# Multi-head attention with coherence gating, a field term and output projection

A Trainium2 kernel in raw Bass, and a series of changes to it. Each change is traced through the code, then its result is given.

The kernel runs 128 steps over four batches; each step scores 128 keys against 512 queries for two heads, and every engine follows its own program inside one block. TensorE first computes score tiles into `smax_all`, VectorE reduces them to negated row maxima and transposes those, and the sync queue copies them into row `MAX_ROW` of `stack`. TensorE then recomputes the scores with that row as an extra contraction row, so that the shift is part of the product. ScalarE and VectorE evacuate PSUM, GpSimd splits operands and prepares values, and small jobs share the `job_ps` banks. All order between engines and DMAs comes from explicit semaphores, most of whose counts follow the step, tile, pair and batch numbers.

## The inputs

The reference program's inputs, by name, type and shape:

~~~text
x: float32 [4, 512, 256]
cond_256: float32 [4, 64]
L0_cond_Wqkv: float32 [768, 256]
L0_cond_bqkv: float32 [768]
L0_cond_Wout: float32 [256, 256]
L0_cond_bout: float32 [256]
L0_cond_Wc1: float32 [256, 320]
L0_cond_bc1: float32 [256]
L0_cond_Wc2: float32 [16, 256]
L0_cond_bc2: float32 [16]
L0_cond_We1: float32 [256, 64]
L0_cond_be1: float32 [256]
L0_cond_We2: float32 [256, 256]
L0_cond_be2: float32 [256]
L0_cond_ln_g: float32 [256]
L0_cond_ln_b: float32 [256]
L1_cond_q_right: float32 [4, 64]
L1_cond_spectral_gate: float32 [1, 1, 1, 64]
~~~

## The kernel

This version passes the check below. Parts that the changes do not touch are left out, as marked.

~~~python
from contextlib import ExitStack
import concourse.bass as bass
from concourse import mybir
ALU = mybir.AluOpType
ACT = mybir.ActivationFunctionType
AX_X = mybir.AxisListType.X
F32 = mybir.dt.float32
F32R = mybir.dt.float32r
P = 128
B, S, E = 4, 512, 256
H, HD, CD = 16, 16, 64
KT = E // P
IT = S // P
HG = 4
G = H // HG
GF = HG * HD
VW = 32
FI = 0.3 * 0.7
COH_EPS = 1e-8
LN_EPS = 1e-5
SCALE = float(HD) ** -0.5
TERMS = 3
MAX_ROW = TERMS * HD
HALF = P // 2
PAIRS = H // 2
K_LO, Q_LO = 0, 2
PER = G * IT * 2
GS = IT * 2
STEPS = B * PER
RING = 6
SMAX = 3
def pair_of(s):
    b, r = divmod(s, PER)
    return b, r // GS, s % IT, r % GS // IT
def step_of(b, g, j, pp):
    return PER * b + GS * g + IT * pp + j
def av_step(n):
    return GS * (n // IT) + IT + 1 + n % IT
AHEAD = 6
FIRST_TILES = (2, 0, 0, 1, 1, 2, 1, 2, 1, 1, 2, 1, 2, 2, 0)
LEAD = AHEAD + sum(FIRST_TILES) - len(FIRST_TILES)
GP = 2
TURN = 32
MAX_PARTS = 16 * (P // TURN)
BP = G * GP
WARM = 4
FIRST, MIDDLE, LAST = range(3)
TILE_PLACES = {0: (FIRST, LAST), 5: (FIRST, LAST), 6: (MIDDLE,), 7: (FIRST, LAST), 8: (LAST,), 10: (FIRST, LAST),
               11: (LAST,), 12: (MIDDLE, LAST), 13: (MIDDLE, LAST)}
def smax_at(s):
    if s < len(FIRST_TILES):
        u = AHEAD + sum(FIRST_TILES[:s])
        return range(u, u + FIRST_TILES[s])
    return range(s + LEAD, min(s + LEAD + 1, STEPS))
def smax_of(u):
    b, r = divmod(u, PER)
    return b, r // GS, r % GS // IT, r % IT
JOB_STEP = {"q0": 1 - PER, "k0": 4 - PER, "q1": 9 - PER, "k1": 12 - PER, "v0": 17 - PER, "v1": 20 - PER,
# ... lines 59 to 61 left out
JOB_STEP_OF = {0: {"q0": -4, "k0": -3, "q1": -2, "k1": -1, "cond": -1, "v0": 0, "v1": 1, "coh0": 2,
# ... lines 63 to 68 left out
FIRST_JOBS = ("v0", "v1", "coh0", "coh1")
RANK = ["cond", "z", "zT", "field", "tokens0", "tokens1", "tokens2", "tokens3", "back0", "back1",
        "field_pre", "amap0", "amap1", "field_pair", "field_logits", "out0", "out1", "out2", "out3",
        "q0", "k0", "q1", "k1", "v0", "v1", "coh0", "coh1"]
BANK_OF = {("cond", 0): 2, ("k0", 0): 1, ("k1", 0): 1, ("v1", 0): 2, ("coh1", 0): 1,
# ... lines 74 to 82 left out
JOB_AT = job_steps()
def job_rank(job):
    return JOB_AT[job], job[0] not in FIRST_JOBS or job[1] > 0, RANK.index(job[0])
JOB_ORDER = sorted(JOB_AT, key=job_rank)
LAST_OUT = STEPS - GS + 1
LAST_OUT_STEPS = {LAST_OUT + i: i for i in range(IT)}
WIDE = STEPS - LEAD + 2
def job_bank(job):
    name = job[0].rstrip("01234567")
    return BANK_OF.get(job, {"tokens": 2, "back": 1, "out": 1, "zT": 1}.get(name, 0))
def job_banks():
    bank, before, last = {}, {}, {0: None, 1: None, 2: None}
    for job in JOB_ORDER:
        k = job_bank(job)
        bank[job], before[job], last[k] = k, last[k], job
    return bank, before, last[1]
JOB_BANK, JOB_BEFORE, LAST_IN_1 = job_banks()
X_HIGH = {7: [(1, 0)], 8: [(1, 1)], **{PER * (b - 2) + 14 + 4 * k: [(b, k)] for b in range(2, B) for k in range(KT)}}
def filled_before(job):
    return sum(JOB_BANK[other] == JOB_BANK[job] for other in JOB_ORDER[:JOB_ORDER.index(job)])
def st_pair(s):
    return 1 if s >= WIDE and (s - WIDE) % 2 else 0
def st_before(s):
    return s - 2 if s >= WIDE + 1 else s - 1
ROW_BV, ROW_BOUT, ROW_END = 0, 256, 512
# ... lines 108 to 110 left out
LEFT = [[(1, 0), (-1, 1), (-1, 2), (-1, 3)], [(1, 1), (1, 0), (-1, 3), (1, 2)],
        [(1, 2), (1, 3), (1, 0), (-1, 1)], [(1, 3), (-1, 2), (1, 1), (1, 0)]]
RIGHT = [[(1, 0), (1, 1), (1, 2), (1, 3)], [(-1, 1), (1, 0), (-1, 3), (1, 2)],
         [(-1, 2), (1, 3), (1, 0), (-1, 1)], [(-1, 3), (-1, 2), (1, 1), (1, 0)]]
def wait(eng, sem, value):
    if value > 0:
        eng.wait_ge(sem, value)
def build(nc, x, xT, wqkT, wvcT, wdir, wc2T, we2T, woutT, w64, rows, frows, cols, pe_table, identity, ones, out):
    with ExitStack() as ctx:
        def sb(name, shape, dt=F32):
            return ctx.enter_context(nc.sbuf_tensor(name, shape, dt))
        def sem(name):
            return ctx.enter_context(nc.semaphore(name))
# ... lines 124 to 128 left out
        wf = sb("wf", [P, KT, E])
        wc2 = sb("wc2", [P, KT, VW])
        c64 = sb("c64", [CD, W64_END])
        row = sb("row", [P, ROW_END])
# ... lines 133 to 148 left out
        coh = sb("coh", [P, IT, H])
        maxima = sb("maxima", [P, 4, TURN])
        max_rows = sb("max_rows", [P, 2, TURN])
        warm = sb("warm", [P, E])
        probs = sb("probs", [P, RING, 2, S])
# ... lines 154 to 183 left out
        def rows_of(b, n):
            if (b, n) == (0, 1):
                return second_f, second_hi, second_lo
            return qk_f[:, :, :], qk_hi[:, :, :], qk_lo[:, :, :]
        w_dir = y[:, 0].rearrange("p i e -> p (i e)").rearrange("p (n a k m) -> p n a k m", n=2, a=2, k=KT)
        smax_all = ctx.enter_context(nc.psum_tensor("smax_ps", [P, SMAX, S], F32))
        st_all = ctx.enter_context(nc.psum_tensor("st_ps", [P, 2, S], F32))
        o_ps = ctx.enter_context(nc.psum_tensor("o_ps", [P, S], F32))
        job_ps = [ctx.enter_context(nc.psum_tensor(f"job_ps{i}", [P, S], F32)) for i in range(2)] + [o_ps]
        def st_banks(s):
            return smax_all[:, 1:3] if st_pair(s) else st_all[:, :, :]
        def direct_bank(pp, side):
            return ((st_all[:, 0], st_all[:, 1]), (o_ps[:, :], st_all[:, 0]))[pp][side]
        def last_out_bank(i):
            return smax_all[:, 0] if i < 2 else job_ps[1][:, :]
        scratch = nc.dram_tensor("qk_scratch", (2, 2, TERMS, P, S), F32, kind="Internal").ap()
        fa_rows = nc.dram_tensor("fa_rows", (B, S), F32, kind="Internal").ap()
        ones_copy = nc.dram_tensor("ones_copy", (1, (PAIRS - GP) * S), F32, kind="Internal").ap()
        ld_col, ld_wqk, ld_wvc, ld_w64, ld_row = map(
            sem, ("ld_col", "ld_wqk", "ld_wvc", "ld_w64", "ld_row"))
        ld_frow = sem("ld_frow")
        ld_we2, ld_wc2, ld_ident, ld_pe, ld_wo = map(sem, ("ld_we2", "ld_wc2", "ld_ident", "ld_pe", "ld_wo"))
        ld_ones = sem("ld_ones")
        ld_wdir = [sem(f"ld_wdir{pp}") for pp in range(2)]
# ... lines 208 to 214 left out
        stack_loaded = [sem(f"stack_loaded{g}") for g in range(G)]
        ones_filled, warm_set, maxima_set = sem("ones_filled"), sem("warm_set"), sem("maxima_set")
        smax_filled, smax_reduced = sem("smax_filled"), sem("smax_reduced")
        max_rows_done, max_loaded = sem("max_rows_done"), sem("max_loaded")
        st_filled, exp_done, av_done, o_raw_done = map(sem, ("st_filled", "exp_done", "av_done", "o_raw_done"))
        v_new_done, v_ready, v_blank = sem("v_new_done"), sem("v_ready"), sem("v_blank")
        v_pairs_done, v_sum_done = sem("v_pairs_done"), sem("v_sum_done")
        h_ready, zs_done, ez_done, coh_done = map(sem, ("h_ready", "zs_done", "ez_done", "coh_done"))
        last_out_filled = sem("last_out_filled")
        norm_step, fvec_done, oT_ready = sem("norm_step"), sem("fvec_done"), sem("oT_ready")
        y_done, out_ready = sem("y_done"), sem("out_ready")
        out_stored = [sem(f"out_stored{n}") for n in range(2)]
        pool_step = sem("pool_step")
        map_spread, amap_done, wf_done = sem("map_spread"), sem("amap_done"), sem("wf_done")
        hE_done, fld_done, fpair_done, frecip_done = map(sem, ("hE_done", "fld_done", "fpair_done", "frecip_done"))
        fdev_done, fsq_done = sem("fdev_done"), sem("fsq_done")
        fpairT_done, fmax_done, fexp_done, fatt_done = map(
            sem, ("fpairT_done", "fmax_done", "fexp_done", "fatt_done"))
        fa_written, fa_loaded = sem("fa_written"), sem("fa_loaded")
        QK = ("q0", "k0", "q1", "k1")
        def read_out(job, b):
            n = int(job[-1]) if job[-1].isdigit() else 0
            if job in QK:
                return qk_f_done, 4 * b + QK.index(job) + 1
            return {
                "v": (v_new_done, 2 * b + n + 1), "zT": (ez_done, b + 1), "field": (fvec_done, b + 1),
                "coh": (h_ready, KT * b + n + 1), "z": (zs_done, b + 1),
                "tokens": (norm_step, 3 * (G * b + n) + 3), "back": (oT_ready, KT * b + n + 1),
                "out": (out_ready, IT * b + n + 1), "cond": (hE_done, 4), "field_pre": (fld_done, 1),
                "amap": (amap_done, n + 1), "field_pair": (fpairT_done, 1), "field_logits": (fexp_done, 1),
            }[job.rstrip("01234567")]
        def job_due(job, b, s):
            return JOB_AT.get((job, b)) == s
        def filled(eng, job, b):
            eng.wait_ge(job_filled[JOB_BANK[job, b]], filled_before((job, b)) + 1)
            return job_ps[JOB_BANK[job, b]]
        def maxima_to_stack(eng, p):
            for k in range(P // TURN):
                dst = stack[MAX_ROW::HALF, 0, p % BP, :].bitcast(F32).rearrange("a (i k q) -> a i k q", i=IT, q=TURN)
                eng.dma_start(dst[:, :, k, :], max_rows[k * TURN:k * TURN + 2 * IT, p % 2, :]).then_inc(max_loaded, 16)
        block = ctx.enter_context(nc.Block())
        @block.sync
        def _(sp):
            sp.dma_start(w_dir[:, 0], wdir[0]).then_inc(ld_wdir[0], 16)
            sp.dma_start(col[:, :], cols).then_inc(ld_col, 16)
            sp.dma_start(w_dir[:, 1], wdir[1]).then_inc(ld_wdir[1], 16)
            sp.dma_start(ident[:, :], identity).then_inc(ld_ident, 16)
            sp.dma_start(ones_copy, ones).then_inc(ld_ones, 16)
            sp.dma_start(w_raw[:, :, 2 * E:4 * E],
                         wvcT.rearrange("(k p) n -> p k n", p=P)).then_inc(ld_wvc, 16)
            sp.dma_start(c64[:, :], w64).then_inc(ld_w64, 16)
            sp.dma_start(wc2[:, :, :], wc2T.rearrange("(k p) n -> p k n", p=P)).then_inc(ld_wc2, 16)
            sp.dma_start(row[:, :], rows.to_broadcast([P, ROW_END])).then_inc(ld_row, 16)
            sp.wait_ge(ld_ones, 16)
            for a in range(2):
                at = a * HALF + MAX_ROW
                sp.dma_start(stack[at:at + 1, 1, GP:PAIRS].bitcast(F32),
                             ones_copy.rearrange("o (n s) -> o n s", s=S)).then_inc(ones_filled, 16)
            def load_x(b):
                wait(sp, x_lo_done, b)
                if b == 1:
                    sp.wait_ge(dir_filled, 4)
                sp.dma_start(x_raw[:, :, :],
                             xT.rearrange("(k p) (b s) -> b p k s", p=P, b=B)[b]).then_inc(ld_x, 16)
            def load_tokens(b):
                wait(sp, y_done, b)
                sp.dma_start(x_tok[:, :, :], x.rearrange("b (i p) e -> b p i e", p=P)[b]).then_inc(ld_tok, 16)
            def write_hi(b, n, side):
                if b:
                    for g in (2 * n, 2 * n + 1):
                        wait(sp, stack_loaded[g], 32 * (b if g else b - 1))
                sp.wait_ge(qk_hi_done, 4 * b + 2 * n + side + 1)
                dst = scratch[n, side].rearrange("t p s -> p t s")
                dst = dst[:, 1:3] if side else dst[:, 0:2]
                sp.dma_start(dst, rows_of(b, n)[1][:, side].bitcast(F32).unsqueeze(1).to_broadcast([P, 2, S])
                             ).then_inc(qk_written, 16)
            def write_lo(b, n, side):
                sp.wait_ge(qk_lo_done, 4 * b + 2 * n + side + 1)
                sp.dma_start(scratch[n, side, K_LO if side else Q_LO],
                             rows_of(b, n)[2][:, side].bitcast(F32)).then_inc(qk_written, 16)
            def read_stack(b, g):
                wait(sp, st_filled, 2 * (PER * (b - 1) + GS * (g + 1)) if b else 0)
                sp.wait_ge(qk_written, 64 * (2 * b + g // 2 + 1))
                for a in range(2):
                    first = g % 2 * HG + 2 * a
                    src = scratch[g // 2].rearrange("a t (r h) s -> (t r) a h s", h=P // HD)
                    sp.dma_start(stack[a * HALF:a * HALF + MAX_ROW, :, 2 * g:2 * g + 2, :].bitcast(F32),
                                 src[:, :, first:first + 2, :]).then_inc(stack_loaded[g], 16)
            def load_maxima(p):
                sp.wait_ge(max_rows_done, p + 1)
                wait(sp, max_loaded, MAX_PARTS * p)
                wait(sp, st_filled, 2 * IT * (p - BP + 1))
                maxima_to_stack(sp, p)
            def load_field(b):
                wait(sp, oT_ready, KT * b)
                sp.dma_start(fa_now[:, :], fa_rows[b:b + 1].to_broadcast([P, S])).then_inc(fa_loaded, 16)
            def store(b, half):
                sp.wait_ge(out_ready, IT * b + 2 * half + 2)
                dst = out.rearrange("b (i p) e -> b p i e", p=P)[b]
                sp.dma_start(dst[:, 2 * half:2 * half + 2, :],
                             y[:, b % 2, 2 * half:2 * half + 2, :]).then_inc(out_stored[b % 2], 16)
            write_hi(0, 0, 0)
            write_lo(0, 0, 0)
            write_hi(0, 0, 1)
            load_maxima(0)
            write_lo(0, 0, 1)
            read_stack(0, 1)
            for side in range(2):
                write_hi(0, 1, side)
                write_lo(0, 1, side)
            load_maxima(1)
            sp.wait_ge(max_loaded, MAX_PARTS * 2)
            read_stack(0, 2)
            load_x(1)
            sp.dma_start(we2[:, :, :], we2T.rearrange("(k p) n -> p k n", p=P)).then_inc(ld_we2, 16)
            sp.dma_start(frow[:, :], frows.to_broadcast([B, FROW_END])).then_inc(ld_frow, 16)
            load_maxima(2)
            read_stack(0, 3)
            sp.dma_start(wo[:, :, :], woutT.rearrange("(k p) n -> p k n", p=P)).then_inc(ld_wo, 16)
            sp.dma_start(pe_tab[:, :], pe_table).then_inc(ld_pe, 16)
            load_maxima(3)
            load_tokens(0)
            load_maxima(4)
            load_x(2)
            write_hi(1, 0, 0)
            write_lo(1, 0, 0)
            write_hi(1, 0, 1)
            write_lo(1, 0, 1)
            load_maxima(5)
            read_stack(1, 0)
            read_stack(1, 1)
            load_maxima(6)
            write_hi(1, 1, 0)
            write_lo(1, 1, 0)
            write_hi(1, 1, 1)
            write_lo(1, 1, 1)
            load_maxima(7)
            read_stack(1, 2)
            load_maxima(8)
            sp.wait_ge(fatt_done, 1)
            sp.dma_start(fa_rows, fexp[:, :]).then_inc(fa_written, 16)
            sp.wait_ge(fa_written, 16)
            load_field(0)
            for b in range(1, B):
                more = b < B - 1
                load_maxima(BP * b + 1)
                read_stack(b, 3)
                if b + 2 < B:
                    load_x(b + 2)
                load_maxima(BP * b + 2)
                if more:
                    write_hi(b + 1, 0, 0)
                    write_lo(b + 1, 0, 0)
                    write_hi(b + 1, 0, 1)
                    write_lo(b + 1, 0, 1)
                load_maxima(BP * b + 3)
                load_tokens(b)
                if more:
                    read_stack(b + 1, 0)
                load_field(b)
                load_maxima(BP * b + 4)
                if b >= 2:
                    store(b - 2, 1)
                if more:
                    write_hi(b + 1, 1, 0)
                    write_lo(b + 1, 1, 0)
                    write_hi(b + 1, 1, 1)
                    write_lo(b + 1, 1, 1)
                load_maxima(BP * b + 5)
                if more:
                    read_stack(b + 1, 1)
                load_maxima(BP * b + 6)
                load_maxima(BP * b + 7)
                if more:
                    read_stack(b + 1, 2)
# ... lines 390 to 392 left out
                else:
                    load_maxima(BP * b + 8)
            for half in range(2):
                store(B - 1, half)
# ... lines 397 to 399 left out
        def _(pool):
            count = [0]
            def chain(ins):
                ins.then_inc(pool_step, 1)
                count[0] += 1
                pool.wait_ge(pool_step, count[0])
            def w_low(n, c0, c1):
                pool.wait_ge(w_hi_done, n + 1)
                nc.gpsimd.tensor_tensor(w_lo[:, :, c0:c1], w_raw[:, :, c0:c1], w_hi[:, :, c0:c1].bitcast(F32),
                                        ALU.subtract).then_inc(w_lo_done, 1)
            def x_low(b):
                pool.wait_ge(x_hi_done, 2 * b + 2)
                nc.gpsimd.tensor_tensor(x_lo[:, b % 2], x_raw[:, :, :], x_hi[:, b % 2].bitcast(F32),
                                        ALU.subtract).then_inc(x_lo_done, 1)
            def qk_high(b, n, side):
                qk_f_of, qk_hi_of, _ = rows_of(b, n)
                pool.wait_ge(qk_f_done, 4 * b + 2 * n + side + 1)
                pool.wait_ge(qk_written, 64 * (2 * b + n))
                nc.gpsimd.tensor_copy(qk_hi_of[:, side, :], qk_f_of[:, side, :]).then_inc(qk_hi_done, 1)
# ... lines 419 to 426 left out
            def sum_values(b):
                pool.wait_ge(v_new_done, 2 * (b + 1))
                wait(pool, fvec_done, b)
                nc.gpsimd.tensor_tensor(v_sum[:, :, :], v_new[:, 0:2], v_new[:, 2:4], ALU.add).then_inc(v_pairs_done, 1)
                pool.wait_ge(v_pairs_done, b + 1)
                nc.gpsimd.tensor_tensor(v_sum[:, 0], v_sum[:, 0], v_sum[:, 1], ALU.add).then_inc(v_sum_done, 1)
            def values(b, g):
                pool.wait_ge(v_new_done, 2 * (b + 1))
                wait(pool, av_done, IT * (G * (b - 1) + g + 1) if b else 0)
                src = v_new[:, :, g * GF:(g + 1) * GF].rearrange("p i (h d) -> p i h d", h=HG)
                part = vals[:, :, g * HG:(g + 1) * HG]
                nc.gpsimd.tensor_tensor(part[:, :, :, 0:HD], src, part[:, :, :, HD:HD + 1]
                                        .to_broadcast([P, IT, HG, HD]), ALU.mult).then_inc(v_ready, 1)
            def y_parts(dst, tmp, src, n):
                d4 = dst.rearrange("p i (c d) -> p i c d", c=4)
                t4 = tmp.rearrange("p i (c d) -> p i c d", c=4)
                s4 = src.rearrange("p i (c d) -> p i c d", c=4)
                return [(d4 if k == 0 else t4, amap[:, :, k].unsqueeze(1).to_broadcast([P, n, 4, CD]),
                         s4[:, :, k].unsqueeze(2).to_broadcast([P, n, 4, CD])) for k in range(4)]
            tmp = prod[:, :, :, :].rearrange("p a b d -> p a (b d)")
            def y_bias(b):
                pool.wait_ge(ld_tok, 16 * (b + 1))
                chain(nc.gpsimd.tensor_tensor(x_tok[:, :, :], x_tok[:, :, :],
                                              row[:, ROW_BOUT:ROW_BOUT + E].unsqueeze(1).to_broadcast([P, IT, E]),
                                              ALU.add))
            def y_product(b, k):
                if k == 0:
                    wait(pool, out_stored[b % 2], 32 * (b // 2))
                dst, a, s = y_parts(y[:, b % 2], tmp, x_tok[:, :, :], IT)[k]
                chain(nc.gpsimd.tensor_tensor(dst, a, s, ALU.mult))
            def y_sum(b, k):
                ins = nc.gpsimd.tensor_tensor(y[:, b % 2], y[:, b % 2], tmp, ALU.add)
# ... lines 459 to 488 left out
            for k in range(4):
                dst = q_prod if k else q_map
                chain(nc.gpsimd.tensor_tensor(dst[:, :, :], quat[:, 0, k].unsqueeze(2).to_broadcast([CD, 4, 4]),
                                              quat[:, 1, k].unsqueeze(1).to_broadcast([CD, 4, 4]), ALU.mult))
                if k:
# ... lines 494 to 505 left out
            def qk_split(b, n, side):
                qk_high(b, n, side)
                qk_low(b, n, side)
            wf_parts = y_parts(wf[:, :, :], tmp[:, 0:KT], wo[:, :, :], KT)
            def wf_product(k):
                chain(nc.gpsimd.tensor_tensor(*wf_parts[k], ALU.mult))
            def wf_sum():
                return nc.gpsimd.tensor_tensor(wf[:, :, :], wf[:, :, :], tmp[:, 0:KT], ALU.add)
# ... lines 514 to 569 left out
        def _(act):
            def x_high(b):
                for k in range(KT):
                    act.wait_ge(ld_x_first[k], 16)
                nc.scalar.activation(x_hi[:, b % 2], x_raw[:, :, :], ACT.Copy).then_inc(x_hi_done, 2)
            def x_high_half(b, k):
                act.wait_ge(ld_x, 16 * b)
                wait(act, h_ready, KT * (b - 1))
                wait(act, v_new_done, 2 * (b - 1))
                nc.scalar.activation(x_hi[:, b % 2, k], x_raw[:, k], ACT.Copy).then_inc(x_hi_done, 1)
            def w_high(loaded, value, c0, c1):
                act.wait_ge(loaded, value)
                nc.scalar.activation(w_hi[:, :, c0:c1], w_raw[:, :, c0:c1], ACT.Copy).then_inc(w_hi_done, 1)
            def direct_high(pp, side):
                act.wait_ge(dir_filled, 2 * pp + side + 1)
                n = 2 * pp + side
                nc.scalar.activation(stack[:, side, pp, :], direct_bank(pp, side), ACT.Identity,
                                     scale=col[:, COL_LOW + side:COL_LOW + side + 1],
                                     bias=col[:, COL_DIR_LOW + n:COL_DIR_LOW + n + 1]).then_inc(dir_hi_done, 1)
            def qk_first(n, side):
                ps = filled(act, QK[2 * n + side], 0)
                m = COL_BQK + 2 * side + n
                nc.scalar.activation(rows_of(0, n)[1][:, side, :], ps[:, :], ACT.Identity,
                                     bias=col[:, m:m + 1]).then_inc(qk_hi_done, 1)
                qk_plain(0, n, side)
# ... lines 595 to 601 left out
            def coherence_hidden(b, blk):
                ps = filled(act, f"coh{blk}", b)
                if b == 0:
                    act.wait_ge(hE_done, 4)
                nc.scalar.activation(hT[:, blk, :], ps[:, :], ACT.Tanh,
                                     bias=percond[:, b, blk:blk + 1]).then_inc(h_ready, 1)
            def coherence_rows(b, ps):
                nc.scalar.activation(zs[:, :], ps, ACT.Identity,
                                     bias=col[:, COL_BC2:COL_BC2 + 1]).then_inc(zs_done, 1)
            def field_sums(b, ps):
                wait(act, oT_ready, KT * b)
                nc.scalar.activation(fvec[:, :], ps[:, 0:KT], ACT.Copy).then_inc(fvec_done, 1)
            def coherence_exp(b, ps):
                wait(act, coh_done, b)
                z4 = ps.rearrange("p (i w) -> p i w", w=VW)
                nc.scalar.activation(ez[:, :, :], z4[:, :, 0:H], ACT.Exp, scale=-1.0).then_inc(ez_done, 1)
            def attention_out(b, g):
                act.wait_ge(av_done, IT * (G * b + g + 1))
                wait(act, norm_step, 3 * (G * b + g))
                nc.scalar.activation(o_raw[:, :], o_ps[:, :], ACT.Copy).then_inc(o_raw_done, 1)
            def map_rows(n):
                ps = filled(act, f"amap{n}", 0)
                nc.scalar.activation(amap[:, 2 * n:2 * n + 2].rearrange("p c k d -> p (c k d)"), ps[:, :],
                                     ACT.Copy).then_inc(amap_done, 1)
            def field_rows():
                ps = filled(act, "field_pre", 0)
                nc.scalar.activation(fld[:, 0, :], ps[0:B, 0:E], ACT.Copy, accum_out=fstat[:, 0:1]).then_inc(fld_done, 1)
            def field_squares():
                act.wait_ge(fdev_done, 1)
                nc.scalar.activation(fld[:, 2, :], fld[:, 1, :], ACT.Square, accum_out=fstat[:, 2:3]).then_inc(fsq_done, 1)
            def field_turned():
                ps = filled(act, "field_pair", 0)
                nc.scalar.activation(fpairT[:, :], ps[:, 0:B], ACT.Copy).then_inc(fpairT_done, 1)
            def field_exp():
                ps = filled(act, "field_logits", 0)
                act.wait_ge(fmax_done, 1)
                nc.scalar.activation(fexp[:, :], ps[0:B, :], ACT.Exp, bias=fstat[:, 5:6],
                                     accum_out=fstat[:, 6:7]).then_inc(fexp_done, 1)
# ... lines 640 to 706 left out
            attention_out(B - 1, G - 1)
        @block.vector
        def _(dve):
            def direct_low(pp, side):
                ps = direct_bank(pp, side)
                n = 2 * pp + side
                dve.wait_ge(dir_hi_done, n + 1)
                nc.vector.scalar_tensor_tensor(out=stack[:, side, pp, :], in0=ps,
                                               scalar=col[:, COL_DIR + n:COL_DIR + n + 1],
                                               in1=stack[:, side, pp, :].bitcast(F32),
                                               op0=ALU.add, op1=ALU.subtract).then_inc(dir_lo_done, 1)
            def values(b, half):
                ps = filled(dve, f"v{half}", b)
                if half == 0:
                    wait(dve, v_ready, G * b)
                    wait(dve, v_sum_done, b)
                if b == 0:
                    dve.wait_ge(ld_row, 16)
                nc.vector.tensor_tensor(
                    v_new[:, 2 * half:2 * half + 2, :], ps[:, :].rearrange("p (i e) -> p i e", i=2),
                    row[:, ROW_BV:ROW_BV + E].unsqueeze(1).to_broadcast([P, 2, E]), ALU.add).then_inc(v_new_done, 1)
            def coherence(b):
                dve.wait_ge(ez_done, b + 1)
                nc.vector.tensor_scalar(coh[:, :, :], ez[:, :, :], COH_EPS / (1.0 - FI), (1.0 + COH_EPS) / (1.0 - FI),
                                        ALU.mult, ALU.add).then_inc(coh_done, 1)
            def normalise(b, g):
                ps = filled(dve, f"tokens{g}", b)
                t4 = ps[:, :].rearrange("p (i h w) -> p i h w", i=IT, h=HG)
                if g == 0:
                    dve.wait_ge(coh_done, b + 1)
                nc.vector.tensor_tensor(den[:, :, :], t4[:, :, :, HD],
                                        coh[:, :, g * HG:(g + 1) * HG], ALU.mult).then_inc(norm_step, 1)
                dve.wait_ge(norm_step, 3 * (G * b + g) + 1)
                nc.vector.reciprocal(rden[:, :, :], den[:, :, :]).then_inc(norm_step, 1)
                dve.wait_ge(norm_step, 3 * (G * b + g) + 2)
                nc.vector.tensor_tensor(
                    o_tok[:, :, g * GF:(g + 1) * GF].rearrange("p i (h d) -> p i h d", h=HG),
                    t4[:, :, :, 0:HD], rden[:, :, :].unsqueeze(3).to_broadcast([P, IT, HG, HD]),
                    ALU.mult).then_inc(norm_step, 1)
            def attention_back(b, blk):
                ps = filled(dve, f"back{blk}", b)
                dve.wait_ge(fvec_done, b + 1)
                dve.wait_ge(fa_loaded, 16 * (b + 1))
                nc.vector.scalar_tensor_tensor(out=oT[:, b % 2, blk, :], in0=fa_now[:, :], scalar=fvec[:, blk:blk + 1],
                                               in1=ps[:, :], op0=ALU.mult, op1=ALU.add).then_inc(oT_ready, 1)
            def output(b, i):
                ps = filled(dve, f"out{i}", b)
                if i == 0:
                    dve.wait_ge(y_done, b + 1)
                nc.vector.tensor_tensor(y[:, b % 2, i, :], ps[:, 0:E], y[:, b % 2, i, :], ALU.add).then_inc(out_ready, 1)
            def last_output(half):
                dve.wait_ge(last_out_filled, half + 1)
                dve.wait_ge(y_done, B)
                dst = y[:, (B - 1) % 2, 2 * half:2 * half + 2, :]
                nc.vector.tensor_tensor(dst, last_out_bank(2 * half).rearrange("p (i e) -> p i e", i=2), dst,
                                        ALU.add).then_inc(out_ready, 2)
            def reduce_scores(u):
                b, g, pp, i = smax_of(u)
                for a in range(2):
                    v = 2 * u + a
                    at = a * IT + i
                    dve.wait_ge(smax_filled, 2 * u + 2)
                    nc.vector.tensor_reduce(maxima[:, u // IT % 4, at:at + 1].bitcast(F32R), smax_all[:, v % SMAX], AX_X,
                                            ALU.max, negate=True).then_inc(smax_reduced, 1)
                if i == IT - 1:
                    p = u // IT
                    dve.wait_ge(smax_reduced, 2 * IT * (p + 1))
                    wait(dve, max_loaded, MAX_PARTS * (p - 1))
                    nc.vector.transpose(max_rows[:, p % 2, :], maxima[:, p % 4, :]).then_inc(max_rows_done, 1)
            def condition():
                ps = filled(dve, "cond", 0)
                for blk in range(KT):
                    nc.vector.tensor_scalar(percond[:, :, blk], ps[:, blk * B:(blk + 1) * B],
                                            col[:, COL_BC1 + blk:COL_BC1 + blk + 1], None, ALU.add).then_inc(hE_done, 1)
                    nc.vector.tensor_scalar(hE[:, blk, :], ps[:, (KT + blk) * B:(KT + blk + 1) * B],
                                            col[:, COL_BE1 + blk:COL_BE1 + blk + 1], 0.0,
                                            ALU.add, ALU.max).then_inc(hE_done, 1)
            def read_jobs(s):
                for b in range(B):
                    for g in range(G):
                        if job_due(f"tokens{g}", b, s):
                            if g == 0:
                                coherence(b)
                            normalise(b, g)
                    for blk in range(KT):
                        if job_due(f"back{blk}", b, s):
                            attention_back(b, blk)
                    if job_due("field_logits", b, s):
                        ps = filled(dve, "field_logits", 0)
                        nc.vector.tensor_reduce(fstat[:, 5:6], ps[0:B, :], AX_X, ALU.max,
                                                negate=True).then_inc(fmax_done, 1)
                    for i in range(IT):
                        if job_due(f"out{i}", b, s):
                            output(b, i)
                    for half in range(2):
                        if job_due(f"v{half}", b, s):
                            values(b, half)
            nc.vector.memset(warm[:, :], 1.0).then_inc(warm_set, 1)
            nc.vector.memset(maxima[:, :, :], 0.0).then_inc(maxima_set, 1)
            dve.wait_ge(maxima_set, 1)
            dve.wait_ge(x_hi_done, 2)
            nc.vector.tensor_tensor(x_lo[:, 0], x_raw[:, :, :], x_hi[:, 0].bitcast(F32),
                                    ALU.subtract).then_inc(x_lo_done, 1)
            dve.wait_ge(ld_col, 16)
            direct_low(0, 0)
            direct_low(0, 1)
            for u in range(IT):
                reduce_scores(u)
            direct_low(1, 0)
            direct_low(1, 1)
            for u in range(IT, AHEAD):
                reduce_scores(u)
            condition()
            for s in range(STEPS):
                read_jobs(s - 1)
                if s == JOB_AT["field_logits", 0] + 2:
                    dve.wait_ge(fexp_done, 1)
                    nc.vector.reciprocal(fstat[:, 7:8], fstat[:, 6:7]).then_inc(frecip_done, 1)
                for u in smax_at(s):
                    reduce_scores(u)
            normalise(B - 1, G - 1)
            attention_back(B - 1, 1)
            last_output(0)
            last_output(1)
        @block.tensor
        def _(pe):
            def claim(job, b):
                if JOB_BEFORE[job, b] is None:
                    wait(pe, dir_lo_done, 3 if JOB_BANK[job, b] == 2 else 0)
                else:
                    pe.wait_ge(*read_out(*JOB_BEFORE[job, b]))
                return job_ps[JOB_BANK[job, b]], job_filled[JOB_BANK[job, b]]
            def split_product(out_ap, stat, mov, part):
                for n in part:
                    k, a, c = ((0, 0, 0), (1, 0, 0), (0, 0, 1), (1, 0, 1), (0, 1, 0), (1, 1, 0))[n]
                    ins = nc.tensor.matmul(out_ap, stat(a, k), mov(c, k), start=(n == 0), stop=(n == 3 * KT - 1))
                return ins
# ... lines 844 to 869 left out
            def direct(pp, side, k):
                if k == 0:
                    pe.wait_ge(ld_wdir[pp], 16)
                    wait(pe, dir_lo_done, 1 if pp and side else 0)
                if pp == side == 0:
                    pe.wait_ge(ld_x_first[k], 16)
# ... lines 876 to 879 left out
            def coherence_rows(b, ps):
                pe.wait_ge(h_ready, KT * (b + 1))
                if b == 0:
                    pe.wait_ge(ld_wc2, 16)
                for k in range(KT):
                    for i in range(IT):
                        ins = nc.tensor.matmul(ps[i * VW:(i + 1) * VW, :], wc2[:, k, :], hT[:, k, i * P:(i + 1) * P],
                                               start=(k == 0), stop=(k == KT - 1))
                return ins
            def coherence_turned(b, ps):
                pe.wait_ge(zs_done, b + 1)
                return nc.tensor.transpose(ps, zs[:, :], ident[:, :])
            def field_out(b, ps):
                pe.wait_ge(v_sum_done, b + 1)
                for blk in range(KT):
                    ins = nc.tensor.matmul(ps[:, blk:blk + 1], v_sum[:, 0, blk * P:(blk + 1) * P],
                                           vals[:, 0, 0, HD:HD + 1], start=True, stop=True)
                return ins
            def narrow(job, products, b):
                ps, done = claim(job, b)
                products(b, ps[:, 0:P]).then_inc(done, 1)
            def by_tokens(b, g):
                ps, done = claim(f"tokens{g}", b)
                pe.wait_ge(o_raw_done, G * b + g + 1)
                for i in range(IT):
                    ins = nc.tensor.transpose(ps[:, i * P:(i + 1) * P], o_raw[:, i * P:(i + 1) * P], ident[:, :])
                ins.then_inc(done, 1)
# ... lines 907 to 921 left out
            def last_output(i, k):
# ... lines 923 to 927 left out
                if k == 1 and i == 0:
                    pe.wait_ge(oT_ready, KT * B)
                at = i % 2 * E
                ins = nc.tensor.matmul(last_out_bank(i)[:, at:at + E], oT[:, (B - 1) % 2, k, i * P:(i + 1) * P], wf[:, k, :],
                                       start=(k == 0 and i % 2 == 0), stop=(k == 1 and i % 2 == 1))
                if k == 1 and i % 2 == 1:
# ... lines 934 to 941 left out
            def map_rows(n):
                ps, done = claim(f"amap{n}", 0)
                pe.wait_ge(map_spread, 1)
                nc.tensor.matmul(ps[:, :], n_ones[:, :], prod[0:CD, 2 * n:2 * n + 2].rearrange("d c k e -> d (c k e)"),
                                 start=True, stop=True).then_inc(done, 1)
# ... lines 947 to 956 left out
            def field_turned():
                ps, done = claim("field_pair", 0)
                pe.wait_ge(fpair_done, 1)
                nc.tensor.transpose(ps[:, 0:B], fpair[:, :], ident[0:B, 0:B]).then_inc(done, 1)
            def field_logits():
                ps, done = claim("field_logits", 0)
                pe.wait_ge(fpairT_done, 1)
                pe.wait_ge(ld_pe, 16)
                nc.tensor.matmul(ps[0:B, :], fpairT[:, :], pe_tab[:, :], start=True, stop=True).then_inc(done, 1)
            def scores_for_max(u):
# ... lines 967 to 969 left out
                elif u % GS == 0:
                    pe.wait_ge(stack_loaded[g], 32 * (b + 1 if g else b))
                wait(pe, smax_reduced, 2 * u + 2 - SMAX)
                for a in range(2):
                    at = a * HALF
                    nc.tensor.matmul(smax_all[:, (2 * u + a) % SMAX], stack[at:at + MAX_ROW, 0, 2 * g + pp, i * P:(i + 1) * P],
                                     stack[at:at + MAX_ROW, 1, 2 * g + pp, :],
                                     start=True, stop=True).then_inc(smax_filled, 1)
            def scores(s):
                b, g, j, pp = pair_of(s)
                if j == 0:
                    pe.wait_ge(max_loaded, MAX_PARTS * (s // IT + 1))
                if s == GS:
                    pe.wait_ge(ones_filled, 32)
                wait(pe, exp_done, st_before(s) + 1)
                if s == WIDE + 1:
                    pe.wait_ge(smax_reduced, 2 * STEPS)
# ... lines 987 to 989 left out
                for a in range(2):
                    at = a * HALF
                    nc.tensor.matmul(banks[:, a], stack[at:at + MAX_ROW + 1, 1, 2 * g + pp, j * P:(j + 1) * P],
                                     stack[at:at + MAX_ROW + 1, 0, 2 * g + pp, :],
                                     start=True, stop=True).then_inc(st_filled, 1)
            def weigh_values(n):
                b, g, j = n // (G * IT), n // IT % G, n % IT
                pe.wait_ge(exp_done, step_of(b, g, j, 1) + 1)
                if j == 0:
# ... lines 999 to 1001 left out
                    pe.wait_ge(v_ready, G * b + g + 1)
                    wait(pe, norm_step, 3 * (G * b + g))
                for h in range(HG):
                    a, pp = divmod(h, 2)
# ... lines 1006 to 1009 left out
            def first_jobs(s):
                for job in ("v0", "v1", "coh0", "coh1"):
                    if job_due(job, 0, s):
                        project(job, 0)
# ... lines 1014 to 1045 left out
            def tiles_at(s, place):
                places = TILE_PLACES.get(s, (FIRST,))
                for n, u in enumerate(smax_at(s)):
                    if places[n] == place:
                        scores_for_max(u)
            def stay_warm(times):
                pe.wait_ge(exp_done, STEPS)
                for _ in range(times):
                    nc.tensor.matmul(st_all[:, 0, 0:P], warm[:, 0:P], warm[:, 0:P], start=True, stop=True)
# ... lines 1055 to 1097 left out
def kernel(x, cond_256, L0_cond_Wqkv, L0_cond_bqkv, L0_cond_Wout, L0_cond_bout, L0_cond_Wc1, L0_cond_bc1,
# ... lines 1099 to 1135 left out
    frows = np.concatenate([f(L0_cond_be2), f(L0_cond_ln_g), f(L0_cond_ln_b)])[None, :]
    bc2, wc2 = zeros(IT, VW), zeros(VW, E)
    bc2[:, :H], wc2[:H] = f(L0_cond_bc2), f(L0_cond_Wc2)
    cols = np.concatenate([by_part(bqkv[:2 * E]).reshape(4, P), f(L0_cond_bc1).reshape(2, P),
                           f(L0_cond_be1).reshape(2, P), low, bc2.reshape(1, P), direct_bias, low_bias]).T
    arrays = {
        "x": f(x), "xT": f(x).reshape(B * S, E).T,
        "wqkT": by_part(wqkv[:2 * E]).T, "wvcT": np.concatenate([wqkv[2 * E:], f(L0_cond_Wc1)[:, :E]]).T,
        "wdir": direct(wqkv).reshape(2, 2, P, KT, P).transpose(0, 4, 1, 3, 2), "wc2T": wc2.T, "we2T": f(L0_cond_We2).T, "woutT": f(L0_cond_Wout).T, "w64": w64,
        "rows": rows, "frows": frows, "cols": cols, "pe_table": table, "identity": np.eye(P, dtype=np.float32),
        "ones": np.ones((1, (PAIRS - GP) * S), np.float32),
# ... lines 1147 to 1149 left out
    aps = [nc.dram_tensor(name, a.shape, F32, kind="ExternalInput").ap() for name, a in arrays.items()]
    out = nc.dram_tensor("out", (B, S, E), F32, kind="ExternalOutput").ap()
# ... lines 1152 to 1154 left out
~~~

## The check

Each version is built for the chip and then run in the instruction-level simulator with its race detector on. The run must end, and the outputs must be finite and agree with the reference within bounds. A version can fail by a data race (a PSUM bank conflict among them), a semaphore race, a deadlock, NaN or inf, wrong values, a read of memory that it has not written, or a refusal by the build. The simulator fills memory that was never written with NaN and refuses most reads of bytes that still belong to an earlier tile.

## Change 1, to the kernel above

~~~diff
--- before.py
+++ after.py
@@ -766,7 +766,7 @@
                     v = 2 * u + a
                     at = a * IT + i
                     dve.wait_ge(smax_filled, 2 * u + 2)
-                    nc.vector.tensor_reduce(maxima[:, u // IT % 4, at:at + 1].bitcast(F32R), smax_all[:, v % SMAX], AX_X,
+                    nc.vector.tensor_reduce(maxima[:, u // IT % 4, at:at + 1], smax_all[:, v % SMAX], AX_X,
                                             ALU.max, negate=True).then_inc(smax_reduced, 1)
                 if i == IT - 1:
                     p = u // IT
~~~

The change makes the `tensor_reduce` in `reduce_scores` write `maxima` in its declared type instead of through a `bitcast(F32R)` view. Two things are to be checked: whether the shift that `scores` takes from row `MAX_ROW` of `stack` remains common to all keys of a query, and whether the values reaching that row are ones its matmul accepts without the F32R write.

`maxima_to_stack` puts one word per query into `stack[MAX_ROW::HALF, 0, p % BP, :]`, rows 48 and 112 of side 0. `scores` streams that side, 49 rows deep, against 128 keys of side 1, and all four key tiles `j` read the same word of a query. The side 1 row that multiplies it is untouched by the diff. `normalise` divides columns `0:HD` by `den`, which is column `HD` times `coh`, so a factor common to a query's keys cancels. The shift stays common whatever its low bits are.

`maxima` and `max_rows` take the default `dt=F32` of `sb`. The F32R view ended at the reduce: the `transpose` reads and writes F32, and the DMA writes `stack` through `.bitcast(F32)`, as the DMAs of the ones row and the `scratch` rows do. The matmul's operand already arrived by an F32 write. The reduce of finite F32 scores gives a finite F32 word. The addresses written, the waits and the `smax_reduced` increments are unchanged.

Verdict: it passes the check.

Result: the version passed the check.

## Change 2, to the kernel above

~~~diff
--- before.py
+++ after.py
@@ -302,7 +302,6 @@
                                  src[:, :, first:first + 2, :]).then_inc(stack_loaded[g], 16)
             def load_maxima(p):
                 sp.wait_ge(max_rows_done, p + 1)
-                wait(sp, max_loaded, MAX_PARTS * p)
                 wait(sp, st_filled, 2 * IT * (p - BP + 1))
                 maxima_to_stack(sp, p)
             def load_field(b):
~~~

The change removes from `load_maxima` the wait for `max_loaded` to reach `MAX_PARTS * p` before the DMAs of pair `p` are issued. Two things are to be checked: whether the transpose into `max_rows[:, p % 2, :]` runs only after earlier DMAs have read that half, and whether `max_loaded` at `MAX_PARTS * (s // IT + 1)` proves that all of that pair's rows have landed in `stack`.

The transpose of pair p writes `max_rows[:, p % 2, :]`, last read by the DMAs of pair p - 2, behind `wait(dve, max_loaded, MAX_PARTS * (p - 1))`. `MAX_PARTS` is 64, four DMAs of 16. That count proves pairs 0 to p - 2 only while no DMA of pair p - 1 can add to it. For pair 5 it is 256, due with tile 23 in step 13.

Pair 4 is issued once `max_rows_done` is 5, after tile 19, which `smax_at(11)` puts in step 11. Its `st_filled` value, 2 * 4 * (4 - 8 + 1), is negative and skipped, and its transpose asked only for 192. Nothing makes SP wait for pair 3's DMAs, which lead from 192 to 256.

The Trainium skill's page "DMA: Bandwidth & Descriptors" states that a later DMA sharing a semaphore can fill an earlier one's count. Three DMAs of pair 3 and the first of pair 4 also make 256. `scores(12)` waits for 256, so PE can pass with part of pair 3's row missing. The transpose's wait has the same fault one step later.

Verdict: it fails with a semaphore race.

Result: the version failed with a semaphore race.

~~~text
SemaphoreRace: SP (I-119) increments semaphore 142:max_loaded from 256 to 272 and is not ordered after PE (I-2467)'s wait for it >= 256, which can be met by SP (I-113) (incremented it to 208), SP (I-114) (incremented it to 224), SP (I-115) (incremented it to 240), SP (I-116) (incremented it to 256) and also by SP (I-114) (incremented it to 224), SP (I-115) (incremented it to 240), SP (I-116) (incremented it to 256) and this update: on hardware the wait may pass after either.
~~~

## Change 3, to the kernel above

~~~diff
--- before.py
+++ after.py
@@ -263,7 +263,6 @@
             sp.dma_start(w_raw[:, :, 2 * E:4 * E],
                          wvcT.rearrange("(k p) n -> p k n", p=P)).then_inc(ld_wvc, 16)
             sp.dma_start(c64[:, :], w64).then_inc(ld_w64, 16)
-            sp.dma_start(wc2[:, :, :], wc2T.rearrange("(k p) n -> p k n", p=P)).then_inc(ld_wc2, 16)
             sp.dma_start(row[:, :], rows.to_broadcast([P, ROW_END])).then_inc(ld_row, 16)
             sp.wait_ge(ld_ones, 16)
             for a in range(2):
@@ -302,7 +301,6 @@
                                  src[:, :, first:first + 2, :]).then_inc(stack_loaded[g], 16)
             def load_maxima(p):
                 sp.wait_ge(max_rows_done, p + 1)
-                wait(sp, max_loaded, MAX_PARTS * p)
                 wait(sp, st_filled, 2 * IT * (p - BP + 1))
                 maxima_to_stack(sp, p)
             def load_field(b):
@@ -313,19 +311,16 @@
                 dst = out.rearrange("b (i p) e -> b p i e", p=P)[b]
                 sp.dma_start(dst[:, 2 * half:2 * half + 2, :],
                              y[:, b % 2, 2 * half:2 * half + 2, :]).then_inc(out_stored[b % 2], 16)
-            write_hi(0, 0, 0)
-            write_lo(0, 0, 0)
-            write_hi(0, 0, 1)
-            load_maxima(0)
-            write_lo(0, 0, 1)
+            for side in range(2):
+                write_hi(0, 0, side)
+                write_lo(0, 0, side)
             read_stack(0, 1)
             for side in range(2):
                 write_hi(0, 1, side)
                 write_lo(0, 1, side)
-            load_maxima(1)
-            sp.wait_ge(max_loaded, MAX_PARTS * 2)
+            load_x(1)
+            sp.dma_start(wc2[:, :, :], wc2T.rearrange("(k p) n -> p k n", p=P)).then_inc(ld_wc2, 16)
             read_stack(0, 2)
-            load_x(1)
             sp.dma_start(we2[:, :, :], we2T.rearrange("(k p) n -> p k n", p=P)).then_inc(ld_we2, 16)
             sp.dma_start(frow[:, :], frows.to_broadcast([B, FROW_END])).then_inc(ld_frow, 16)
             load_maxima(2)
~~~

The change drops `load_maxima(0)`, `load_maxima(1)` and two `max_loaded` waits from the sync queue, and moves the `wc2` load and `load_x(1)`. Two things are to be checked: whether `max_loaded` reaches each value that `scores` and `reduce_scores` wait for, through the DMAs of the pairs meant, and whether `load_x(1)`, now ahead of `read_stack(0, 2)`, waits on nothing that needs that read.

`max_loaded` rises by the four DMAs of 16 in `maxima_to_stack`. The first call left on the sync queue is `load_maxima(2)`, which opens with `sp.wait_ge(max_rows_done, p + 1)`, a wait for 3. `scores(0)` has `j == 0` and waits for 64. Vector reduces tiles 0 to 5 ahead of its loop, transposing once, and then needs `smax_filled` >= 14 for tile 6. The third transpose follows tile 11, a tile of step 5, and itself asks for `max_loaded` >= 64.

So PE stands in `scores(0)` with the counter at 0, tile 11 is not reduced and transposed, `max_rows_done` stays below 3, and SP issues no DMA that would raise `max_loaded`. The circle is closed.

`load_x(1)` waits for `x_lo_done` >= 1 and `dir_filled` >= 4. Vector's `direct_low(1, 1)`, ahead of tile 4, already comes after both; `stack_loaded[2]` is first needed at tile 16. This place holds. The wait dropped inside `load_maxima` lets pairs overlap on one counter, but no pair is ever issued, so the deadlock comes first.

Verdict: it deadlocks.

Result: the version deadlocked.

~~~text
DeadlockException: Deadlock detected!
simulate(): machine quiescent with 21 timeline(s) still parked — deadlock:
  core 0 I-1376: parked on SemWait { wait: SyncWait { sync_type: semaphore, id: 139, ant_name: Some("smax_filled"), wait_mode: sem_ge_imm, wait_value: Some(14), wait_reg: None }, receive_overhead_ns: 7 }
  core 0 I-1378: parked on DeviceAcquire { device: Engine { engine: DVE, component: WAIT_STAGE }, role: OTHER, parts: DeviceParts { mask: 65535, mode: 0 } }
  core 0 I-1380: parked on DeviceAcquire { device: Engine { engine: DVE, component: WAIT_STAGE }, role: OTHER, parts: DeviceParts { mask: 65535, mode: 0 } }
  core 0 I-1382: parked on DeviceAcquire { device: Engine { engine: DVE, component: WAIT_STAGE }, role: OTHER, parts: DeviceParts { mask: 65535, mode: 0 } }
[cut]
~~~
